# A change to a kernel

A Trainium2 kernel in raw Bass. Each change is traced through the code before it is run; then its result is given, and at the end why.

## The inputs

From the reference program:

~~~python
kernel_name = 'mk_seq_postln_d1_jaxref_r8_e8b795'
~~~

The reference program's inputs, by name, type and shape:

~~~text
L0_attn_x: float32 [4, 1024, 128]
L0_attn_Wqa: float32 [128, 64]
L0_attn_Wqb: float32 [64, 128]
L0_attn_Wkva: float32 [128, 32]
L0_attn_Wkvb: float32 [32, 64]
L0_attn_Wout: float32 [128, 128]
L0_attn_bout: float32 [128]
L0_ffn_Wqkv: float32 [6, 128, 3072]
L0_ffn_q_scale: float32 [6, 64]
L0_ffn_k_scale: float32 [6, 64]
L0_ffn_Wo: float32 [6, 1024, 128]
L0_ffn_ln_g: float32 [6, 128]
L0_ffn_ln_b: float32 [6, 128]
L0_ffn_W1: float32 [6, 128, 682]
L0_ffn_b1: float32 [6, 682]
L0_ffn_W2: float32 [6, 341, 128]
L0_ffn_b2: float32 [6, 128]
~~~

## The kernel

This version passes the check below. Parts that the changes do not touch are left out, as marked.

~~~python
import concourse.bass as bass
from concourse import mybir
from contextlib import ExitStack
fp32 = mybir.dt.float32
bf16 = mybir.dt.bfloat16
i32 = mybir.dt.int32
ALU = mybir.AluOpType
ACT = mybir.ActivationFunctionType
AX = mybir.AxisListType
P = 128
BATCH, SEQ, DIM = 4, 1024, 128
MASKED = -1e30
DEPTH, HEADS, DH, WINDOW = 6, 16, 64, 32
INNER = HEADS * DH
FF = DIM * 4 * 2 // 3
FF_BLOCKS = [(0, 128), (128, 128), (256, FF - 256)]
QK_SCALE = 8.0
PAIR = 2 * P
POS = SEQ // PAIR
ROUNDS = DEPTH * BATCH
PAIRS = ROUNDS * POS
MAX_LAG = 3
HP = HEADS // 2
RSQRT_MAGIC = 0x5F3759DF
FLT_MAX = 3.4028235e38
SMALL = dict(g=0, b=1, b1a=2, b1g=5, b2=8)
N_SMALL = 9
class Ring:
    def __init__(self, stage_names):
        self.stage_names = stage_names
# ... lines 31 to 37 stand in the diff
        found = [i for i in range(names.index(name)) if self.slots[names[i]] == slot]
        while not found:
            t = t - 1
            if isinstance(t, int) and t < -1:
                return None
            names = self.names_of_step(t)
            start -= len(names)
            found = [start + i for i in range(len(names)) if self.slots[names[i]] == slot]
        return found[-1]
    def needed(self, step, name, after=None):
        places = [self.last_in_bank(step, name)]
        if after is not None:
            places.append(self.names(step.t).index(after))
        places = [p for p in places if p is not None]
        return self.before(step.t) + max(places) + 1 if places else None
    def names(self, t):
        return [s for s, lag in self.stage_names if not isinstance(t, int) or 0 <= t - lag < PAIRS]
# ... lines 55 to 61 stand in the diff
        return sum(len(self.names(s)) for s in range(-1, MAX_LAG))
    def at(self, step, name):
        return self.slots[name], self.before(step.t) + self.names(step.t).index(name)
class Step:
    def __init__(self, layer, b, p):
        self.layer, self.b, self.p = layer, b, p
        self.f = BATCH * layer + b
        self.t = POS * self.f + p
    def pair(self, lag):
        return Pair(self, lag)
class Pair:
    def __init__(self, step, lag):
        self.step, self.lag = step, lag
        q = step.p - lag
        self.p = q % POS
        self.f = step.f + q // POS
        self.layer = step.layer + (step.b + q // POS) // BATCH
        self.n = step.t - lag
        self.par = self.p % 2
        self.k = 2 * self.f + self.p // 2
        self.exists = not isinstance(self.n, int) or 0 <= self.n < PAIRS
def dram_rows(region, f, row, count):
    return region[bass.ds(f, 1), row:row + count, :].rearrange("one t d -> (one t) d")
def local_layers(nc, x_dram, x1_dram, w):
    with ExitStack() as ctx:
        def sb(name, shape, dt=fp32):
            return ctx.enter_context(nc.sbuf_tensor(name, shape, dt))
        def sem(name):
            return ctx.enter_context(nc.semaphore(name))
        w_qkv = sb("w_qkv", [P, 3 * INNER])
        w_o = sb("w_o", [P, HP, DIM])
        w_1 = sb("w_1", [P, 2 * FF])
        w_2 = sb("w_2", [P, 3, DIM])
        small = sb("small", [P, N_SMALL])
        qk_row = sb("qk_row", [P, 4, DH])
        rotary = sb("rotary", [P, SEQ // P, 4, DH])
        table = sb("table", [P, SEQ // P, 2, 4, DH // 2])
        ident = sb("ident", [P, P])
        ident_b = sb("ident_b", [P, P], bf16)
        mask = sb("mask", [P, 2, 4, 2, 2 * WINDOW], bf16)
        xs = [sb(f"xs{i}", [P, 2, DIM]) for i in range(2)]
        xr = [sb(f"xr{i}", [P, 2, DIM]) for i in range(2)]
        xs1 = [sb(f"xs1{i}", [P, 2, DIM]) for i in range(2)]
        x1 = [sb(f"x1{i}", [P, 2, DIM]) for i in range(2)]
        x2 = [sb(f"x2{i}", [P, 2, DIM]) for i in range(2)]
        xT = sb("xT", [P, PAIR])
        sq = [sb(f"sq{i}", [P, HEADS, DH]) for i in range(2)]
        products = sb("products", [P, 2, 2 * HEADS, 2, DH])
        qk_rot = sb("qk_rot", [P, 2, 2 * INNER])
        ss = sb("ss", [P, 2, 2 * HEADS])
        rnorm = sb("rnorm", [P, 2, 2 * HEADS])
        clamped = sb("clamped", [P, 2, 2 * HEADS])
        root_t = sb("root_t", [P, 2 * HEADS])
        root_u = sb("root_u", [P, 2 * HEADS])
        minus_half = sb("minus_half", [P, 2])
        epsilon = sb("epsilon", [P, 2])
        var_eps = sb("var_eps", [P, 2])
        rstd = sb("rstd", [P, 2])
        neg_mean = sb("neg_mean", [P, 2])
        v = [sb(f"v{i}", [P, 2, INNER]) for i in range(2)]
        v_back = [sb(f"v_back{i}", [P, 2, INNER]) for i in range(2)]
        qT = sb("qT", [P, HP, PAIR])
        kT = [sb(f"kT{i}", [P, HP, WINDOW + PAIR]) for i in range(2)]
        prob = [sb(f"prob{i}", [P, HEADS, 2 * WINDOW]) for i in range(2)]
        row_max = sb("row_max", [P, 2, HEADS])
        row_sum = sb("row_sum", [P, 2, HEADS])
        inv_sum = sb("inv_sum", [P, 2, HEADS])
        probT = [sb(f"probT{i}", [P, HP, P]) for i in range(2)]
        attnT = sb("attnT", [P, HP, PAIR])
        yT = sb("yT", [P, PAIR])
        y2T = sb("y2T", [P, PAIR])
        stats = sb("stats", [P, 2, 6])
        mean_var = sb("mean_var", [P, 2, 2])
        xn = sb("xn", [P, 2, DIM])
        xnT = sb("xnT", [P, PAIR])
        gate = sb("gate", [P, 3, PAIR])
        bank_d = [ctx.enter_context(nc.psum_tensor(f"bank_d{i}", [P, 512], fp32)) for i in range(3)]
        scores = ctx.enter_context(nc.psum_tensor("scores", [P, HP, 2, 2 * WINDOW], fp32))
        bank_a = [ctx.enter_context(nc.psum_tensor(f"bank_a{i}", [P, 512], fp32)) for i in range(3)]
        chunks = [(a, kind, c) for a in range(2) for kind in "qk" for c in range(2)]
        chunks += [(a, "v", c) for a in range(2) for c in range(2)]
        qk_chunks, v_chunks = chunks[:8], chunks[8:]
        EARLY = 4
        early, late = [(x, -1) for x in qk_chunks[:EARLY]], [(x, 0) for x in qk_chunks[EARLY:]]
        v0, v1, v2, v3 = ((x, 0) for x in v_chunks)
        ring_d = Ring(late + [("aA", 3), ("aB", 3), ("y", 2)] + early + [("y2", 3)])
        ring_a = Ring([(f"qk{i}", 1) for i in range(8)]
                      + [v0, ("xn", 3), ("yT", 2), ("gA", 3), ("PT0", 1), ("PT1", 1), v1, ("gB", 3), v2,
                         ("PT2", 1), ("PT3", 1), v3, ("xT", -1)]
                      + [("O00", 1), ("O01", 1), ("O10", 1), ("O11", 1), ("y2T", 3)])
        constants_ready = sem("constants_ready")
        rotary_in = sem("rotary_in")
        zeros_ready = sem("zeros_ready")
        xs_in = [sem(f"xs_in{i}") for i in range(2)]
        xr_in = [sem(f"xr_in{i}") for i in range(2)]
        xs1_in = [sem(f"xs1_in{i}") for i in range(2)]
        v_back_in = [sem(f"v_back_in{i}") for i in range(2)]
        x1_out, x2_out = sem("x1_out"), sem("x2_out")
        wqk_in, wv_in, wo_in, wffn_in, qkrow_in = sem("wqk_in"), sem("wv_in"), sem("wo_in"), sem("wffn_in"), sem("qkrow_in")
        d_filled, d_free = sem("d_filled"), sem("d_free")
        a_filled, a_free = sem("a_filled"), sem("a_free")
        squared = sem("squared")
        var_ready = sem("var_ready")
        qk_ready = sem("qk_ready")
        table_ready = sem("table_ready")
        scores_ready, scores_used = sem("scores_ready"), sem("scores_used")
        exp_done, inv_ready, prob_ready = sem("exp_done"), sem("inv_ready"), sem("prob_ready")
        xn_ready = sem("xn_ready")
        v_link = sem("v_link")
        p_link = sem("p_link")
# ... lines 172 to 181 stand in the diff
            for t in range(PAIRS, PAIRS + MAX_LAG):
                step_fn(Step(DEPTH, 0, t - PAIRS))
        def prev(s):
            if s.p:
                return Step(s.layer, s.b, s.p - 1)
            return Step(s.layer, s.b - 1, POS - 1) if s.b else Step(s.layer - 1, BATCH - 1, POS - 1)
        def chunk_at(pair, i):
            s = pair.step
            if i < EARLY and pair.lag == 0:
                s = prev(s)
            return ring_d.at(s, chunks[i])
        def in_rounds(s):
            return not isinstance(s.t, int) or s.t < PAIRS
        def later(n, first=1):
            return not isinstance(n, int) or n >= first
        def runs(pair):
            return pair.exists
        @block.sync
        def _(sp):
            def load_w_qkv(layer, lo, hi, done):
                sp.dma_start(w_qkv[:, lo:hi], w["Wqkv"][bass.ds(layer, 1), :, lo:hi]
                             .rearrange("one k n -> (one k) n")).then_inc(done, 16)
            def load_qk_rows(layer):
                sp.dma_start(qk_row[:, :, :], w["qk_rows"][bass.ds(layer, 1), :]
                             .rearrange("one (r d) -> one r d", d=DH).to_broadcast([P, 4, DH])).then_inc(qkrow_in, 16)
            def load_wo(layer):
                sp.dma_start(w_o[:, :, :], w["Wo"][bass.ds(layer, 1), :, :]
                             .rearrange("one (c k) n -> k (one c) n", k=P)).then_inc(wo_in, 16)
            def load_ffn(layer):
                layer = bass.ds(layer, 1)
                sp.dma_start(w_1[:, :], w["W1"][layer, :, :].rearrange("one k n -> (one k) n")).then_inc(wffn_in, 16)
                sp.dma_start(w_2[:, 0:2, :], w["W2"][layer, 0:2 * P, :]
                             .rearrange("one (c k) n -> k (one c) n", k=P)).then_inc(wffn_in, 16)
                sp.dma_start(w_2[0:FF - 2 * P, 2, :], w["W2"][layer, 2 * P:FF, :]
                             .rearrange("one k n -> (one k) n")).then_inc(wffn_in, 16)
                sp.dma_start(small[:, :], w["small"][layer, :, :].rearrange("one k n -> (one k) n")).then_inc(wffn_in, 16)
            def load_shifted(dst, region, f, p, s):
                row = 1 + PAIR * p
                lo = dram_rows(region, f, row, PAIR).rearrange("(a t) d -> t a d", a=2)
                hi = dram_rows(region, f, row - 1, PAIR).rearrange("(a t) d -> t a d", a=2)
                sp.dma_start(dst[:, :, 0:DIM // 2], lo[:, :, 0:DIM // 2]).then_inc(s, 16)
                sp.dma_start(dst[:, :, DIM // 2:DIM], hi[:, :, DIM // 2:DIM]).then_inc(s, 16)
            def load_xs(pair):
                load_shifted(xs[pair.par], x_dram, pair.f, pair.p, xs_in[pair.par])
            sp.dma_start(rotary[:, :, :, :], w["rotary"]).then_inc(rotary_in, 16)
            load_xs(Step(0, 0, 0).pair(0))
            load_w_qkv(0, 0, 2 * INNER, wqk_in)
            load_qk_rows(0)
            load_w_qkv(0, 2 * INNER, 3 * INNER, wv_in)
            load_wo(0)
            load_ffn(0)
            def step(s):
                new, now, back1, back2, back3 = (s.pair(lag) for lag in (-1, 0, 1, 2, 3))
                if not isinstance(s.t, int) or s.t > MAX_LAG:
                    sp.wait_ge(x2_out, 16 * (s.t - MAX_LAG))
                if runs(now):
                    load_xs(new)
                if runs(back2):
                    sp.dma_start(xr[back2.par][:, :, :], dram_rows(x_dram, back2.f, 1 + PAIR * back2.p, PAIR)
                                 .rearrange("(a t) d -> t a d", a=2)).then_inc(xr_in[back2.par], 16)
                if runs(now) and s.b == 0 and s.p == 0:
                    sp.wait_ge(table_ready, POS * (s.layer + 1))
                    load_qk_rows((s.layer + 1) % DEPTH)
                if runs(now) and s.b == BATCH - 1 and s.p == POS - 1:
                    sp.wait_ge(d_filled, chunk_at(now, 7)[1] + 1)
                    load_w_qkv((s.layer + 1) % DEPTH, 0, 2 * INNER, wqk_in)
                if runs(back2):
                    sp.wait_ge(d_free, ring_d.at(s, "y")[1] + 1)
                    sp.dma_start(x1_dram[1 + PAIR * back2.p:1 + PAIR * (back2.p + 1), :]
                                 .rearrange("(a t) d -> t a d", a=2), x1[back2.par][:, :, :]).then_inc(x1_out, 16)
                    sp.wait_ge(x1_out, 16 * (back2.n + 1))
                    if later(back2.n, 2):
                        sp.wait_ge(xn_ready, back2.n - 1)
                    row = 1 + PAIR * back2.p
                    for lo, hi, r in ((0, DIM // 2, row), (DIM // 2, DIM, row - 1)):
                        sp.dma_start(xs1[back2.par][:, :, lo:hi], x1_dram[r:r + PAIR, lo:hi]
                                     .rearrange("(a t) d -> t a d", a=2)).then_inc(xs1_in[back2.par], 16)
                if runs(back2) and s.b == 0 and s.p == 1 and in_rounds(s):
                    load_wo(s.layer)
                if runs(now):
# ... lines 262 to 268 left out
                    if s.b == BATCH - 1 and s.p == POS - 1:
                        load_w_qkv((s.layer + 1) % DEPTH, 2 * INNER, 3 * INNER, wv_in)
                if runs(back3):
                    sp.wait_ge(d_free, ring_d.at(s, "y2")[1] + 1)
                    sp.dma_start(dram_rows(x_dram, back3.f + BATCH, 1 + PAIR * back3.p, PAIR)
                                 .rearrange("(a t) d -> t a d", a=2), x2[back3.par][:, :, :]).then_inc(x2_out, 16)
                    if s.b == 0 and s.p == 2 and in_rounds(s):
                        load_ffn(s.layer)
            rounds(sp, step)
            sp.wait_ge(x2_out, 16 * PAIRS)
        @block.tensor
        def _(pe):
# ... lines 281 to 297 left out
            def project(s, i):
                a, kind, c = chunks[i]
                if i == 0:
                    if s.b == BATCH - 1 and s.p == POS - 1:
                        pe.wait_ge(wqk_in, 16 * (s.layer + 2))
                    pe.wait_ge(a_free, ring_a.at(s, "xT")[1] + 1)
                if i == 8 and s.b == 0 and s.p == 0:
                    pe.wait_ge(wv_in, 16 * (s.layer + 1))
# ... lines 306 to 372 left out
            def times_wo(s):
                if s.b == 0 and s.p == 2 and in_rounds(s):
                    pe.wait_ge(wo_in, 16 * (s.layer + 1))
# ... lines 376 to 405 left out
            transpose_x(Step(-1, BATCH - 1, POS - 1))
            for i in range(EARLY):
                project(Step(-1, BATCH - 1, POS - 1), i)
            def step(s):
# ... lines 410 to 435 left out
                if runs(back3):
                    if s.b == 0 and s.p == 3:
                        pe.wait_ge(wffn_in, 64 * (s.layer + 1))
# ... lines 439 to 471 left out
        def _(act):
# ... lines 473 to 487 left out
            def copy_v(s, i):
# ... lines 489 to 491 left out
                a, _, c = chunks[i]
# ... lines 493 to 499 left out
            def copy_qk(s, pair, i):
# ... lines 501 to 505 left out
                else:
                    out = kT[pair.par][:, hps, WINDOW + P * a:WINDOW + P * (a + 1)]
                    if a == 1:
                        nxt = kT[1 - pair.par][:, hps, 0:WINDOW]
                        nc.scalar.activation(nxt, bank[:, :, P - WINDOW:P], ACT.Copy,
                                             scale=0.0 if pair.p == POS - 1 else 1.0)
# ... lines 512 to 533 left out
            def step(s):
# ... lines 535 to 546 left out
                if runs(back3):
                    if s.b == 0 and s.p == 3:
                        act.wait_ge(wffn_in, 64 * (s.layer + 1))
# ... lines 550 to 585 left out
            copy_x(Step(-1, BATCH - 1, POS - 1))
            for i in range(EARLY):
                square(Step(-1, BATCH - 1, POS - 1).pair(-1), i)
            rounds(act, step)
        @block.vector
        def _(dve):
# ... lines 592 to 619 left out
            def rotate(pair, i):
# ... lines 621 to 623 left out
                if i == 0:
                    dve.wait_ge(table_ready, POS * pair.layer + pair.p + 1)
# ... lines 626 to 661 left out
            def step(s):
# ... lines 663 to 673 left out
                if runs(back3):
                    if s.b == 0 and s.p == 3:
                        dve.wait_ge(wffn_in, 64 * (s.layer + 1))
# ... lines 677 to 694 left out
                if s.p == POS - 1:
# ... lines 696 to 701 left out
            for i in range(EARLY):
                rotate(Step(-1, BATCH - 1, POS - 1).pair(-1), i)
            rounds(dve, step)
        @block.gpsimd
        def _(pool):
# ... lines 707 to 727 left out
            def make_table(layer, p):
                pool.wait_ge(qkrow_in, 16 * (layer + 1))
# ... lines 730 to 738 left out
            for p in range(POS):
# ... lines 740 to 779 left out
            def step(s):
# ... lines 781 to 793 left out
                if runs(now):
# ... lines 795 to 798 left out
                    if s.b == BATCH - 1:
                        make_table(s.layer + 1, s.p)
                if s.p == POS - 1:
# ... lines 802 to 829 left out
class MiscFills:
# ... lines 831 to 849 left out
    def number(self, b, g, name):
        if isinstance(b, int) and b == -1:
            return PREPARE.index(name)
        return len(self.names) * b + (len(PREPARE) + self.names.index((g, name)))
    def prepared(self, b, name):
        if isinstance(b, int) and b == 0:
            return self.number(-1, None, name)
        return self.number(b - 1, A_KV - 1, name)
def mla_attention(nc, x_in, x_dram, neg_dram, w):
    with ExitStack() as ctx:
# ... lines 860 to 921 left out
        def batches(eng, body):
            body(0)
            with nc.Fori(1, BATCH, engines=[eng.engine], hint_back_edge=True) as b:
                body(b)
        def later(b):
            return not isinstance(b, int) or b > 0
        @block.sync
        def _(sp):
# ... lines 930 to 949 left out
            def body(b):
# ... lines 951 to 954 left out
                load_x((b + 1) % BATCH)
# ... lines 956 to 960 left out
            sp.wait_ge(y_out, 16 * BATCH)
            sp.wait_ge(x_load, 16 * (BATCH + 1))
        @block.tensor
        def _(pe):
            def fill(number):
                if not isinstance(number, int) or number >= 1:
# ... lines 967 to 994 left out
            def max_unit(g, G, m):
# ... lines 996 to 998 left out
                if not isinstance(n, int) or n >= 2:
# ... lines 1000 to 1010 left out
            def transposed_scores(g, G, u):
                qb, kt = UNITS[u]
                n = N_UNITS * G + u
                if not isinstance(n, int) or n >= 2:
# ... lines 1015 to 1027 left out
            def times_v(g, G, u):
                qb, kt = UNITS[u]
                if u in (0, HALF_DONE + 1):
                    n = 2 * G + (u > 0)
                    if not isinstance(n, int) or n >= 1:
# ... lines 1033 to 1118 left out
        def _(act):
# ... lines 1120 to 1144 left out
            def body(b):
# ... lines 1146 to 1151 left out
                for g in range(A_KV):
                    G = A_KV * b + g
                    num = lambda name: fills.number(b, g, name)
                    for u, (qb, kt) in enumerate(UNITS):
                        n = N_UNITS * G + u
                        act.wait_ge(st_filled, n + 1)
                        if not isinstance(n, int) or n >= 3:
# ... lines 1159 to 1179 left out
        def _(dve):
# ... lines 1181 to 1304 left out
        def _(pool):
# ... lines 1306 to 1327 left out
def closing_norm(nc, x_dram, out):
    with ExitStack() as ctx:
# ... lines 1330 to 1333 left out
        x_first = [sb(f"x_first{b}", [P, TILES, DIM]) for b in range(BATCH)]
        x_last = [sb(f"x_last{b}", [P, TILES, DIM]) for b in range(BATCH)]
        normed = [sb(f"normed{b}", [P, TILES, DIM]) for b in range(BATCH)]
# ... lines 1337 to 1339 left out
        loaded = [sem(f"c_loaded{b}") for b in range(BATCH)]
# ... lines 1341 to 1345 left out
        def _(sp):
            for b in range(BATCH):
                sp.dma_start(x_first[b][:, :, :], tiled(x_dram[b, 1:1 + SEQ, :])).then_inc(loaded[b], 16)
                sp.dma_start(x_last[b][:, :, :], tiled(x_dram[ROUNDS + b, 1:1 + SEQ, :])).then_inc(loaded[b], 16)
            for b in range(BATCH):
                sp.wait_ge(norm_done, b + 1)
                sp.dma_start(tiled(out[b, :, :]), normed[b][:, :, :]).then_inc(stored, 16)
            sp.wait_ge(stored, 16 * BATCH)
        @block.vector
        def _(dve):
# ... lines 1356 to 1360 left out
            for b in range(BATCH):
# ... lines 1362 to 1365 left out
def clear_first_rows(nc, x_dram, x1_dram):
    with ExitStack() as ctx:
# ... lines 1368 to 1371 left out
        def _(dve):
            nc.vector.memset(zeros[:, :], 0.0).then_inc(zeroed, 1)
        @block.sync
        def _(sp):
            sp.wait_ge(zeroed, 1)
            sp.dma_start(x_dram[:, 0, :], zeros[0:ROUNDS + BATCH, :]).then_inc(rows_out, 16)
            sp.dma_start(x1_dram[0:1, :], zeros[0:1, :]).then_inc(rows_out, 16)
            sp.wait_ge(rows_out, 32)
def build(nc, w, out):
    x_dram = nc.dram_tensor("x_layers", [ROUNDS + BATCH, 1 + SEQ, DIM], fp32, kind="Internal").ap()
# ... lines 1382 to 1412 left out
def pack_vectors(np, a):
# ... lines 1414 to 1417 left out
    small = np.zeros((DEPTH, P, N_SMALL), np.float32)
# ... lines 1419 to 1424 left out
def kernel(**inputs):
# ... lines 1426 to 1439 left out
    out = nc.dram_tensor("out_dram", (BATCH, SEQ, DIM), fp32, kind="ExternalOutput").ap()
    build(nc, w, out)
    return run_bass_kernel_spmd(nc, [arrays], core_ids=[0]).results[0]["out_dram"]
~~~

## The check

Each version is built for the chip and then run in the instruction-level simulator with its race detector on. The run must end, and the outputs must be finite and agree with the reference within bounds. A version can fail by a data race, a semaphore race, a deadlock, NaN or inf, wrong values, a read of memory that it has not written, or a refusal by the build. The simulator fills memory that was never written with NaN and refuses most reads of bytes that still belong to an earlier tile. The race detector takes semaphore waits and drains, with what follows from them, as order. Queue order serves between TensorE's matmuls and transposes, except in the row-tile case below; on another engine it does not order a compute instruction's write after an earlier compute instruction's read, whatever the distance. It also counts as data races, when nothing orders them, two engines on one PSUM bank and 32-partition quadrant, reads included; two matmuls from different row tiles of one tiling mode into one bank and quadrant; and two Pool instructions in which different Q7 cores both read or both write the same 16 partitions, the cores being counted from each operand's start partition. A wait on an engine's compute instruction covers its earlier compute instructions. Most reads of SBUF or PSUM bytes last written under another tensor's name are refused, padding included.

## Change 1, to the kernel above

~~~diff
--- before.py
+++ after.py
@@ -31,7 +31,7 @@
         self.full = len(stage_names)
         self.slots = {name: i % 3 for i, (name, _) in enumerate(stage_names)}
     def names_of_step(self, t):
-        return [n for n, _ in self.stage_names] if isinstance(t, int) and MAX_LAG <= t < PAIRS else self.names(t)
+        return self.names(t)
     def last_in_bank(self, step, name):
         names, slot = self.names(step.t), self.slots[name]
         start, t = 0, step.t
@@ -55,7 +55,7 @@
     def before(self, t):
         if isinstance(t, int) and t < MAX_LAG:
             return sum(len(self.names(s)) for s in range(-1, t))
-        if isinstance(t, int) and t > PAIRS:
+        if isinstance(t, int) and t >= PAIRS:
             return self.before(t - 1) + len(self.names(t - 1))
         return self.full * (t - MAX_LAG) + self.before_full()
     def before_full(self):
@@ -172,10 +172,7 @@
         INIT = 4
         block = ctx.enter_context(nc.Block())
         def rounds(eng, step_fn, last_fn=None):
-            for b in range(BATCH):
-                for p in range(POS):
-                    step_fn(Step(0, b, p))
-            with nc.Fori(1, DEPTH, engines=[eng.engine], hint_back_edge=True) as layer:
+            for layer in range(DEPTH):
                 for b in range(BATCH):
                     for p in range(POS):
                         step_fn(Step(layer, b, p))
~~~

### Trace

1. Hunks in order.
 - `names_of_step` drops its special case and always returns `self.names(t)`. It feeds `last_in_bank` and `needed` for both PSUM rings.
 - `before` applies its recursive form from `t >= PAIRS` instead of `t > PAIRS`. It sets the counts waited for on d_filled, d_free, a_filled and a_free.
 - `rounds` replaces one unrolled layer plus a `Fori` over layers 1 to 5 by a Python loop over all six layers. Every `s.t` becomes an int. No buffer, shape or pool changes.

2. Constants: ROUNDS = 24, POS = 1024/256 = 4, PAIRS = 96, MAX_LAG = 3. Steps run t = 0..95, then the tail 96, 97, 98 through `step_fn(Step(DEPTH, 0, t - PAIRS))`. The tail is unchanged. The order of b and p is the same, so each engine meets the same sequence of steps.

3. Which steps change their name lists? `names(t)` keeps a stage if `0 <= t - lag < PAIRS`. At t = 3..94 every lag from -1 to 3 qualifies, so the list is full, as with a symbolic t. At t = 95, lag -1 gives 96, so ring_d loses the four `early` chunks and ring_a loses "xT". Formerly t was symbolic there and those stages were present.

4. Does the count follow? ring_d has 4 + 3 + 4 + 1 = 12 names, ring_a has 8 + 13 + 5 = 26. For t = 3..95, `self.full * (t - MAX_LAG) + self.before_full()` sums full steps 3..t-1, which is right. At t = 96 the new branch gives before(95) + 8 for ring_d and before(95) + 25 for ring_a, matching step 95's shortened lists. With the old `t > PAIRS` it would have counted four and one too many. At 97, before(96) + len(names(96)) continues that. The counts close.

5. Bank history: "aA" at t = 96 may look back into step 95. `names_of_step(95)` now returns the short list, and `start -= len(names)` subtracts the same length that `before` added. Slots come from `self.slots` by name and do not shift. For a look-back at t = 0, `if isinstance(t, int) and t < -1` ends the search. The arithmetic closes if the engines really emit nothing for the removed stages.

6. Do they? `Pair.exists` is `0 <= self.n < PAIRS` for an int, so `s.pair(-1)` at t = 95 has n = 96 and exists is False. A guard `runs(new)` skips the stages on PE, ACT and DVE together. A guard `runs(now)` would reach `pe.wait_ge(a_free, ring_a.at(s, "xT")[1] + 1)`, whose `index` raises because "xT" is absent. The PE, ACT and DVE step guards are left out. This remains an open risk of a build failure.

7. SP at t = 95: `if runs(now): load_xs(new)` still issues. new.f = 24, p = 0; x_dram has 28 regions, so it is in bounds. That region's rows come from n = 80, and the wait `16 * (s.t - MAX_LAG)` = 16 * 92 covers its store. Row 0 comes from `clear_first_rows`. The data is defined, though possibly nobody reads it.

8. Other end loads: `load_qk_rows(0)` in layer 5 takes qkrow_in to 112, and `make_table(6, p)` waits for 16 * 7 = 112 since it stands under `runs(now)`. The last wqk load takes wqk_in to 16 * 7; its wait `16 * (s.layer + 2)` sits in `project(s, 0)` and vanishes if that call is skipped. Could this DMA overlap the next section's tensors? The last wv load at t = 95 has no printed consumer in either form: its wait needs i == 8 with b == 0, p == 0 in a running pair. How the Block end treats outstanding DMAs is not printed, so the dropped wqk and xs waits stay a smaller risk.

9. Loop-dependent guards: `later(back2.n, 2)` and `s.t > MAX_LAG` become int tests that hold throughout layers 1 to 5. Negative-index cases occur only in layer 0, already int before. `load_wo(s.layer)` and `load_ffn(s.layer)` are excluded in the tail by `in_rounds`. For s.layer = 1, wffn_in reaches 64 * 2, matching `64 * (s.layer + 1)`. `(s.layer + 1) % DEPTH` gives 0 at layer 5.

10. A middle trip, t = 50: before is 12 * 47 + before_full for ring_d, identical to the symbolic value. Semaphore totals do not grow; the end wait is still 16 * 96 on x2_out. Only code size grows, and no printed limit is met.

11. Weighing: all ring edits agree with a truncated step 95. The riskiest place is the lag -1 work of step 95; its count is closed by `t >= PAIRS` with `names(95)`, provided the unprinted guards test the new pair. A build failure through `index` comes next, then an unwaited closing load. The forecast is a pass, with moderate confidence.

Verdict before the run: it passes the check (chance of passing: 63 in 100).

### Result

The version passed the check. It also gave the right result on a Trainium2 chip.

## Why change 1 passed

A near version deadlocked:

~~~text
DeadlockException: Deadlock detected!
simulate(): machine quiescent with 54 timeline(s) still parked — deadlock:
  core 0 I-46522: parked on SemWait { wait: SyncWait { sync_type: semaphore, id: 144, ant_name: Some("a_free"), wait_mode: sem_ge_imm, wait_value: Some(2467), wait_reg: None }, receive_overhead_ns: 29 }
  core 0 I-54947: parked on SemWait { wait: SyncWait { sync_type: semaphore, id: 143, ant_name: Some("a_filled"), wait_mode: sem_ge_imm, wait_value: Some(2468), wait_reg: None }, receive_overhead_ns: 8 }
~~~

From that version to this one:

~~~diff
--- before.py
+++ after.py
@@ -32,5 +32,5 @@
         self.slots = {name: i % 3 for i, (name, _) in enumerate(stage_names)}
     def names_of_step(self, t):
-        return [n for n, _ in self.stage_names] if isinstance(t, int) and MAX_LAG <= t < PAIRS else self.names(t)
+        return self.names(t)
     def last_in_bank(self, step, name):
         names, slot = self.names(step.t), self.slots[name]
@@ -56,5 +56,5 @@
         if isinstance(t, int) and t < MAX_LAG:
             return sum(len(self.names(s)) for s in range(-1, t))
-        if isinstance(t, int) and t > PAIRS:
+        if isinstance(t, int) and t >= PAIRS:
             return self.before(t - 1) + len(self.names(t - 1))
         return self.full * (t - MAX_LAG) + self.before_full()
~~~

The risk is step t = 95, where `t` used to be symbolic and every stage was emitted. Unrolled, `names(95)` drops the lag -1 stages: "xT" from `ring_a`, leaving 25 of 26, and four early chunks from `ring_d`, leaving 8 of 12.

The first tail step counts from `before(96)`. For `ring_a`, `before_full()` is 1 + 5 + 21 + 22 = 49. The closed form therefore gives 26 * 93 + 49 = 2467, although only 2466 fills exist. `t >= PAIRS` with `names(95)` gives 2466.

The near version kept `t > PAIRS`, so "qk0" had index 2467 and its reader waited for `a_filled` 2468. After "qk0" that semaphore holds 2467. "qk1" looks back to "y2T", one place before the step, and needs `a_free` 2467, which stands at 2466. Those are the message's two values. That these two stages are the parked pair is likely, since the message names no stages.

Here "qk0" has index 2466, its reader needs 2467, and "qk1" needs `a_free` 2466. The rule comes from the code: a semaphore target must count only emitted fills. `names_of_step` likewise keeps look-back on emitted stages. Changing only one of the two lines was not run.

The trace in hindsight. Step 4 decided it, with step 5 for the look-back: `before(96)` must use the shortened lists, 8 names and 25 names. Recounted, this gives 1141 for `ring_d` against 1145 from the closed form, and 2466 for `ring_a` against 2467. Step 4's "four and one too many" is exactly the near version's error. Step 6 rested on left-out guards in the tensor, scalar and vector blocks. The pass settles that building raised no `index` error and that the emitted stages fit the counts. Step 8 left open the closing loads without a printed wait; the simulator reported no fault from them, and the chip run gave the right result.

To carry over. When a symbolic loop is unrolled and boundary stages thereby disappear, recompute the ring's cumulative count and its look-back at the first step after the loop, and compare both with the fills really emitted in the last loop step.
